# A change to a kernel

A Trainium2 kernel in Tile for eight cores. Each change is traced through the code before it is run; then its result is given, and at the end why.

## The inputs

From the reference program:

~~~python
kernel_name = 'mk_cond_resid_d1_seqx_r4_689616'
~~~

The reference program's inputs, by name, type and shape, before any split over the cores:

~~~text
x: bfloat16 [2, 1024, 256]
cond_1024: bfloat16 [2, 256]
L0_cond_w_q: bfloat16 [256, 256]
L0_cond_b_q: bfloat16 [256]
L0_cond_w_k: bfloat16 [256, 256]
L0_cond_b_k: bfloat16 [256]
L0_cond_w_v: bfloat16 [256, 256]
L0_cond_b_v: bfloat16 [256]
L0_cond_w_o: bfloat16 [256, 256]
L0_cond_b_o: bfloat16 [256]
L0_cond_w_f1: bfloat16 [256, 1024]
L0_cond_b_f1: bfloat16 [1024]
L0_cond_w_f2: bfloat16 [1024, 256]
L0_cond_b_f2: bfloat16 [256]
L0_cond_w_ada: bfloat16 [256, 1536]
L0_cond_b_ada: bfloat16 [1536]
~~~

## The kernel

This version passes the check below.

~~~python
import math
import numpy as np
import concourse.bass as bass
import concourse.mybir as mybir
from concourse.libnrt import (
    TRN2_NUM_CORES_PER_NODE,
    PhysicalAddress,
    get_dma_mask_from_physical,
    logical_to_physical_core_id,
)
from concourse.kernels.custom_comms.operand import DstId, remote_transfer
AF = mybir.ActivationFunctionType
OP = mybir.AluOpType
AX = mybir.AxisListType
BF = mybir.dt.bfloat16
F32 = mybir.dt.float32
NODE = TRN2_NUM_CORES_PER_NODE
D, H, HD, FF = 256, 16, 16, 1024
P = 128
EPS = 1e-7
MAXT = float(np.float32(1.0 - 1e-5))
A = float(np.arctanh(np.float64(MAXT)))
LNA2 = 2.0 * math.log(A)
def _beta(a, b):
    return math.exp(math.lgamma(a) + math.lgamma(b) - math.lgamma(a + b))
C = _beta(HD / 2, 0.5) / _beta(D / 2, 0.5)
LNC = math.log(C)
TINY = 1e-18
VW = HD + 1
KW = 2 * 256
KVW = KW + 2 * H * VW
WARM = 36
def input_shard_spec():
    return {
        "x": ("core_a", ("core_b", "hbm"), None),
        "cond_1024": ("core_a", None),
    }
def _engines(ps, pd, taken, n):
    free = get_dma_mask_from_physical(ps, pd) & ~taken
    mine = [e for e in range(16) if free >> e & 1][:n]
    assert len(mine) == n
    return sum(1 << e for e in mine)
def kernel(tc, ins, outs):
    nc = tc.nc
    V, S, G, T = nc.vector, nc.scalar, nc.gpsimd, nc.tensor
    x_d = ins["x"]
    cond_d = ins["cond_1024"]
    w = lambda n: ins["L0_cond_" + n]
    out_d = outs[0]
    from contextlib import ExitStack
    ctx = ExitStack()
    with ctx:
        cp = ctx.enter_context(tc.tile_pool(name="const", bufs=1))
        wp = ctx.enter_context(tc.tile_pool(name="work", bufs=2))
        pp = ctx.enter_context(tc.tile_pool(name="probs", bufs=3))
        ps_s = ctx.enter_context(tc.tile_pool(name="ps_s", bufs=2, space=bass.MemoryType.PSUM))
        ps_o = ctx.enter_context(tc.tile_pool(name="ps_o", bufs=1, space=bass.MemoryType.PSUM))
        ps_m = ctx.enter_context(tc.tile_pool(name="ps_m", bufs=2, space=bass.MemoryType.PSUM))
        xt = cp.tile([P, 2, D], BF, name="xt")
        xv = x_d[0].rearrange("(t p) d -> p t d", p=P)
        nc.sync.dma_start(out=xt[:], in_=xv)
        wada = cp.tile([P, 2, 6 * D], BF, name="wada")
        wada_v = w("w_ada").rearrange("(k p) n -> p k n", p=P)
        S.dma_start(out=wada[:, :, 0:512], in_=wada_v[:, :, 0:512])
        condT = cp.tile([P, 2], BF, name="condT")
        S.dma_start(out=condT[:], in_=cond_d.rearrange("o (k p) -> p (o k)", p=P))
        S.preload_act_table_set("natural_log_exp_and_others")
        bada_r = cp.tile([1, 6 * D], BF, name="bada_r")
        nc.sync.dma_start(out=bada_r[:], in_=w("b_ada").rearrange("(o n) -> o n", o=1))
        wkqv = cp.tile([P, 2, 3 * D], BF, name="wkqv")
        bkqv = cp.tile([1, 3 * D], BF, name="bkqv")
        for i, n in enumerate("kqv"):
            nc.sync.dma_start(out=wkqv[:, :, i * D : (i + 1) * D], in_=w("w_" + n).rearrange("(k p) n -> p k n", p=P))
        for i, n in enumerate("kqv"):
            nc.sync.dma_start(out=bkqv[:, i * D : (i + 1) * D], in_=w("b_" + n).rearrange("(o n) -> o n", o=1))
        wf1 = cp.tile([P, 2, FF], BF, name="wf1")
        nc.sync.dma_start(out=wf1[:], in_=w("w_f1").rearrange("(k p) n -> p k n", p=P))
        comb = cp.tile([P, 8, 512], BF, name="comb")
        nc.sync.dma_start(out=comb[:, :, 0:D], in_=w("w_f2").rearrange("(k p) n -> p k n", p=P))
        nc.sync.dma_start(out=wada[:, :, 512:1536], in_=wada_v[:, :, 512:1536])
        wo2 = cp.tile([P, 2, 512], BF, name="wo2")
        nc.sync.dma_start(out=wo2[:, :, 0:D], in_=w("w_o").rearrange("(k p) n -> p k n", p=P))
        bf1_r = cp.tile([1, FF], BF, name="bf1_r")
        nc.sync.dma_start(out=bf1_r[:], in_=w("b_f1").rearrange("(o n) -> o n", o=1))
        bo2 = cp.tile([P, 2, D], BF, name="bo2")
        nc.sync.dma_start(out=bo2[:, 0], in_=w("b_o").rearrange("(o n) -> o n", o=1).broadcast_to([P, D]))
        bf2 = cp.tile([P, 2, D], BF, name="bf2")
        nc.sync.dma_start(out=bf2[:, 0], in_=w("b_f2").rearrange("(o n) -> o n", o=1).broadcast_to([P, D]))
        ones = cp.tile([P, P], BF, name="ones")
        V.memset(ones[:], 1.0)
        ident = cp.tile([P, P], BF, name="ident")
        hmask = cp.tile([P, 8, P], BF, name="hmask")
        V.memset(ident[:], 1.0)
        V.memset(hmask[:], 1.0)
        G.affine_select(out=ident[:], in_=ident[:], compare_op=OP.is_equal, fill=0.0, base=0,
                        pattern=[[-1, P]], channel_multiplier=1)
        gath = cp.tile([P, 8, 2, D], BF, name="gath")
        V.memset(gath[:], 0.0)
        G.affine_select(out=hmask[:], in_=hmask[:], compare_op=OP.is_ge, fill=0.0, base=0,
                        pattern=[[-HD, 8], [0, P]], channel_multiplier=1)
        G.affine_select(out=hmask[:], in_=hmask[:], compare_op=OP.is_ge, fill=0.0, base=HD - 1,
                        pattern=[[HD, 8], [0, P]], channel_multiplier=-1)
        e4 = cp.tile([1, 4], BF, name="e4")
        V.memset(e4[:, 0:2], 0.0)
        V.memset(e4[:, 2:4], 1.0)
        sh4 = cp.tile([P, 2, 4], BF, name="sh4")
        V.memset(sh4[:], 0.0)
        recv = cp.tile([P, 3, KVW], BF, name="recv")
        kv = cp.tile([P, KVW], BF, name="kv")
        kT_loc = kv[:, 0:KW].rearrange("p (h n) -> p h n", h=2)
        v_loc = kv[:, KW:KVW].rearrange("p (c h e) -> p c h e", c=2, h=H)
        V.memset(v_loc[:, :, :, HD:VW], 1.0)
        def kT(c):
            if c < 2:
                return kT_loc[:, :, c * P : (c + 1) * P]
            d, cc = (c - 2) // 2, c % 2
            return recv[:, d, 0:KW].rearrange("p (h n) -> p h n", h=2)[:, :, cc * P : (cc + 1) * P]
        def vv(c):
            if c < 2:
                return v_loc[:, c]
            d, cc = (c - 2) // 2, c % 2
            return recv[:, d, KW:KVW].rearrange("p (c h e) -> p c h e", c=2, h=H)[:, cc]
        def small(name, shape):
            return wp.tile([P] + shape, F32, name=name)
        def act(out, in_, func, scale=1.0, bias=0.0, **kw):
            return S.activation(out, in_, func, bias=bias, scale=scale, **kw)
        tt, ts, stt = V.tensor_tensor, V.tensor_scalar, V.scalar_tensor_tensor
        def dot(in0, in1, accum, name, scale=1.0):
            j = wp.tile([P, D], F32, name=name)
            V.tensor_tensor_reduce(out=j[:], in0=in0, in1=in1, scale=scale, scalar=0.0, op0=OP.mult, op1=OP.add, accum_out=accum)
        def norm2(in_, accum, name, eng):
            if eng is S:
                j = wp.tile([P, D], F32, name=name)
                act(j[:], in_, AF.Square, accum_out=accum)
            else:
                dot(in_, in_, accum, name)
        with tc.collective(replica_groups=[list(range(8))], shared_outs=[recv[:], gath[:]], sems=3) as cc:
            sem_kv, sem_y0, sem_y1 = cc.sems
            sem_y = [sem_y0, sem_y1]
            manual = tc.manual_schedule(engines={mybir.EngineType.PE, mybir.EngineType.Activation, mybir.EngineType.DVE, mybir.EngineType.Pool})
            manual.__enter__()
            warm = ps_m.tile([P, P], F32, name="pm")
            for i in range(WARM):
                T.matmul(warm[:], lhsT=ones[:], rhs=ones[:], start=True, stop=True)
            bn = cp.tile([P, 2, 6], F32, name="bn1")
            mv = cp.tile([P, 2, 2], F32, name="mv1")
            x2 = cp.tile([P, 2], F32, name="x2")
            xc = cp.tile([P, 2, D], BF, name="xc")
            sm = small("lna", [12, 2])
            lnx, n1, d, L1, L2, e, vr, lnv, m1, lnM, w_, l2 = (sm[:, i, :] for i in range(12))
            rw = cp.tile([P, 2, 2], F32, name="rw")
            v_, si = rw[:, :, 0], rw[:, :, 1]
            for t in range(2):
                norm2(xt[:, t, :], x2[:, t : t + 1], "jx", S)
                V.bn_stats(out=bn[:, t, :], in_=xt[:, t, :])
            for t in range(2):
                V.bn_aggr(out=mv[:, t, :], in_=bn[:, t, :])
                ts(xc[:, t, :], xt[:, t, :], mv[:, t, 0:1], None, op0=OP.subtract)
            act(lnx, x2[:], AF.Ln, bias=TINY)
            act(n1, lnx, AF.Exp, scale=0.5)
            ts(d, n1, EPS, MAXT, op0=OP.max, op1=OP.min)
            act(L1, d, AF.Ln, scale=1.0, bias=1.0)
            act(L2, d, AF.Ln, scale=-1.0, bias=1.0)
            pT = ps_m.tile([P, 2, 2 * P], BF, name="pm")
            for t in range(2):
                for h in range(2):
                    T.transpose(pT[:, h, t * P : (t + 1) * P], xc[:, t, h * P : (h + 1) * P], ident[:])
            pa = ps_m.tile([P, 4], F32, name="pm")
            for j in (2, 3, 0, 1):
                for k in range(2):
                    T.matmul(pa[:, j : j + 1], lhsT=wada[:, k, j * P : (j + 1) * P], rhs=condT[:, k : k + 1], start=(k == 0), stop=False, skip_group_check=True)
                T.matmul(pa[:, j : j + 1], lhsT=bada_r[0:1, j * P : (j + 1) * P], rhs=ones[0:1, 0:1], start=False, stop=True, skip_group_check=True)
            sc1 = cp.tile([P, 2], F32, name="sc1")
            sh2c = cp.tile([P, 2], BF, name="sh2c")
            shsq = cp.tile([P, 2], BF, name="shsq")
            xcT = cp.tile([P, 2, 2 * P], BF, name="xcT")
            sqT = cp.tile([P, 2, 2 * P], BF, name="sqT")
            tt(out=L1, in0=L1, in1=L2, op=OP.subtract)
            V.reciprocal(L2, L1)
            ts(sc1[:], pa[:, 2:4], 1.0, None, op0=OP.add)
            stt(out=e, in0=n1, scalar=EPS, in1=L2, op0=OP.max, op1=OP.mult)
            V.tensor_copy(sh4[:, :, 0:2], pa[:, 0:2].unsqueeze(2).broadcast_to([P, 2, 2]))
            stt(out=vr, in0=e, scalar=4e-6, in1=e, op0=OP.mult, op1=OP.mult)
            ts(xcT[:, 0, :], pT[:, 0, :], sc1[:, 0:1], None, op0=OP.mult)
            act(xcT[:, 1, :], pT[:, 1, :], AF.Identity, scale=sc1[:, 1:2])
            tt(out=vr, in0=vr, in1=mv[:, :, 1], op=OP.add)
            act(lnv, vr, AF.Ln)
            act(v_, lnv, AF.Exp, scale=0.5)
            tt(out=shsq[:], in0=sh4[:, :, 0], in1=sh4[:, :, 0], op=OP.mult)
            ts(sh2c[:], sh4[:, :, 0], 2.0, None, op0=OP.mult)
            tt(out=sqT[:], in0=xcT[:], in1=xcT[:], op=OP.mult)
            rows4 = cp.tile([4, 3 * D], BF, name="rows4")
            for a, b in ((0, 512), (512, 768)):
                pr4 = ps_m.tile([4, b - a], F32, name="pm")
                for k in range(2):
                    T.matmul(pr4[:], lhsT=sh4[:, k, :], rhs=wkqv[:, k, a:b], start=(k == 0), stop=False)
                T.matmul(pr4[:], lhsT=e4[:], rhs=bkqv[:, a:b], start=False, stop=True)
                S.copy(rows4[:, a:b], pr4[:])
            pn = ps_m.tile([P, 5], F32, name="pm")
            for h in range(2):
                T.matmul(pn[:, 4:5], lhsT=ones[:], rhs=shsq[:, h : h + 1], start=(h == 0), stop=(h == 1))
            for t in range(2):
                for h in range(2):
                    T.matmul(pn[:, t : t + 1], lhsT=xcT[:, h, t * P : (t + 1) * P], rhs=sh2c[:, h : h + 1], start=(h == 0), stop=(h == 1))
            pKQ = [ps_o.tile([P, 512], F32, name=f"O{t}") for t in range(2)]
            pV = ps_s.tile([P, 2, D], F32, name="s")
            pys = [(pKQ[0][:], 0, 0, 512), (pV[:, 0], 0, 512, 768), (pKQ[1][:], 1, 0, 512), (pV[:, 1], 1, 512, 768)]
            for h in range(2):
                T.matmul(pn[:, 2:3], lhsT=sqT[:, h, 0:P], rhs=ones[:, 0:1], start=(h == 0), stop=(h == 1))
            for h in range(2):
                T.matmul(pn[:, 3:4], lhsT=sqT[:, h, P : 2 * P], rhs=ones[:, 0:1], start=(h == 0), stop=(h == 1))
            for i, (o, t, a, b) in enumerate(pys):
                for k in range(2):
                    T.matmul(o, lhsT=xcT[:, k, t * P : (t + 1) * P], rhs=wkqv[:, k, a:b], start=(k == 0 and i != 3), stop=False, skip_group_check=True)
            s12 = cp.tile([P, 5], F32, name="s12")
            V.tensor_copy(s12[:], pn[:])
            stt(out=m1, in0=v_, scalar=s12[:, 4:5], in1=s12[:, 0:2], op0=OP.mult, op1=OP.add)
            tt(out=m1, in0=m1, in1=v_, op=OP.mult)
            tt(out=m1, in0=m1, in1=s12[:, 2:4], op=OP.add)
            act(lnM, m1, AF.Ln, bias=TINY)
            stt(out=l2, in0=lnM, scalar=-LNA2, in1=lnv, op0=OP.add, op1=OP.max)
            act(si, l2, AF.Exp, scale=0.5)
            hl = cp.tile([P, 2, 2, 2], BF, name="hl")
            V.tensor_copy(hl[:, :, :, 0], rw[:])
            tt(out=hl[:, :, :, 1], in0=rw[:], in1=hl[:, :, :, 0], op=OP.subtract)
            prT = ps_m.tile([4, 2, P], BF, name="pm")
            for t in range(2):
                T.transpose(prT[:, t, :], hl[:, t].rearrange("p a b -> p (a b)"), ident[:])
            rowsT = cp.tile([4, 2, P], BF, name="rowsT")
            V.tensor_copy(rowsT[:], prT[:])
            ts(l2, l2, -2.0 * LNC, None, op0=OP.add)
            for o, t, a, b in pys:
                T.matmul(o, lhsT=rowsT[:, t, :], rhs=rows4[:, a:b], start=False, stop=True, skip_group_check=True)
            qm = [cp.tile([P, 2, 8, P], BF, name=f"qm{t}") for t in range(2)]
            qT = [cp.tile([P, 2, P], BF, name=f"qT{t}") for t in range(2)]
            src = {(t, n): (pKQ[t][:] if n == 2 else pV[:, t]) for t in range(2) for n in (1, 2)}
            hsv, fac = {}, {}
            for t in range(2):
                for n in (1, 2):
                    hsv[t, n] = (cp.tile([P, n * D], BF, name=f"sq{t}{n}"), cp.tile([P, n, H], F32, name=f"hs{t}{n}"),
                                 cp.tile([P, n], F32, name=f"tot{t}{n}"), cp.tile([P, n, H], F32, name=f"f{t}{n}"))
            def h_sq(t, n):
                act(hsv[t, n][0][:], src[t, n], AF.Square)
            def h_red(t, n):
                sq, hs, tot, f = hsv[t, n]
                V.tensor_reduce(out=hs[:].rearrange("p a h -> p (a h)"), in_=sq[:].rearrange("p (g e) -> p g e", e=HD), axis=AX.X, op=OP.add)
                V.tensor_reduce(out=tot[:], in_=hs[:], axis=AX.X, op=OP.add)
            def h_ln(t, n):
                sq, hs, tot, f = hsv[t, n]
                act(hs[:], hs[:], AF.Ln, scale=1.0 / (A * A), bias=TINY)
                act(tot[:], tot[:], AF.Ln, scale=1.0 / (A * A * C * C), bias=TINY)
            def h_max(t, n):
                sq, hs, tot, f = hsv[t, n]
                stt(out=hs[:], in0=hs[:], scalar=l2[:, t : t + 1], in1=tot[:].unsqueeze(2).broadcast_to([P, n, H]), op0=OP.max, op1=OP.max)
            def h_exp(t, n):
                sq, hs, tot, f = hsv[t, n]
                act(f[:], hs[:], AF.Exp, scale=-0.5)
            def h_mul(out, t, n, a):
                tt(out=out, in0=src[t, n][:, a * D : (a + 1) * D].rearrange("p (h e) -> p h e", h=H),
                   in1=hsv[t, n][3][:, a, :].unsqueeze(2).broadcast_to([P, H, HD]), op=OP.mult)
            kq = [cp.tile([P, 2, H, HD], BF, name=f"kq{t}") for t in range(2)]
            def h_tr(t, a):
                pq = ps_m.tile([P, 2, P], BF, name="pm")
                for h in range(2):
                    T.transpose(pq[:, h, :], kq[t][:, a].rearrange("p h e -> p (h e)")[:, h * P : (h + 1) * P], ident[:])
                return pq
            def mask(eng, t, hg):
                half, h0 = hg // 2, (hg % 2) * 4
                eng.tensor_tensor(out=qm[t][:, half, h0 : h0 + 4], in0=qT[t][:, half].unsqueeze(1).broadcast_to([P, 4, P]), in1=hmask[:, h0 : h0 + 4], op=OP.mult)
            h_sq(0, 2)
            h_red(0, 2)
            h_sq(0, 1)
            h_sq(1, 2)
            h_ln(0, 2)
            h_red(0, 1)
            h_max(0, 2)
            h_exp(0, 2)
            h_sq(1, 1)
            h_mul(kq[0][:, 0], 0, 2, 0)
            h_mul(kq[0][:, 1], 0, 2, 1)
            pk = h_tr(0, 0)
            pq = h_tr(0, 1)
            h_red(1, 2)
            h_ln(0, 1)
            S.copy(kT_loc[:, :, 0:P], pk[:])
            S.copy(qT[0][:], pq[:])
            h_ln(1, 2)
            mask(V, 0, 0)
            h_max(0, 1)
            h_exp(0, 1)
            h_max(1, 2)
            h_exp(1, 2)
            mask(V, 0, 1)
            mask(G, 0, 2)
            mask(G, 0, 3)
            h_mul(v_loc[:, 0, :, 0:HD], 0, 1, 0)
            O = [None, None]
            def scores(t, c, half):
                sp = ps_s.tile([P, 2, 512], F32, name="s")
                for j in range(2):
                    T.matmul(sp[:, j, :], lhsT=kT(c)[:, half, :], rhs=qm[t][:, half, 4 * j : 4 * j + 4, :].rearrange("p h q -> p (h q)"), start=True, stop=True)
                return sp
            def probs(sp):
                pt = pp.tile([P, 2, 4, P], BF, name="pt")
                act(pt[:].rearrange("p c h q -> p c (h q)"), sp[:], AF.Exp, scale=0.25)
                return pt
            def values(t, c, half, pt):
                if O[t] is None:
                    O[t] = ps_o.tile([P, H * VW], F32, name=f"O{t}")
                for hh in range(8):
                    hd = half * 8 + hh
                    T.matmul(O[t][:, hd * VW : (hd + 1) * VW], lhsT=pt[:, hh // 4, hh % 4, :], rhs=vv(c)[:, hd, :],
                             start=(c == 0 and hd == 0), stop=(c == 7), skip_group_check=True)
            def second_half():
                h_mul(kq[1][:, 0], 1, 2, 0)
                h_red(1, 1)
                pk = h_tr(1, 0)
                h_ln(1, 1)
                S.copy(kT_loc[:, :, P : 2 * P], pk[:])
                h_max(1, 1)
                yield
                h_exp(1, 1)
                h_mul(v_loc[:, 1, :, 0:HD], 1, 1, 0)
                exchange()
                h_mul(kq[1][:, 1], 1, 2, 1)
                pq = h_tr(1, 1)
                V.tensor_copy(qT[1][:], pq[:])
                yield
                for hg in range(4):
                    mask(V, 1, hg)
                    yield
            def exchange():
                for arm in tc.SwitchCoreId([mybir.EngineType.Pool], n=NODE):
                    ps = arm.pa.phys
                    taken, transfers = 0, []
                    for d in (1, 2, 3):
                        pd = ps ^ d
                        e = _engines(ps, pd, taken, 5)
                        taken |= e
                        pa_ = PhysicalAddress.from_phys(pd)
                        transfers.append(remote_transfer(dst_ids=[DstId(rid=pa_.rid, pnc=pa_.pnc)], dma_engine_mask=e,
                                                         remote_sem=sem_kv.sem, src=kv[:], dst=recv[:, d - 1, :]))
                    cc.remote_dma_fused(transfers)
                cc.wait_inc(sem_kv, 15, acquire=[recv[:]])
            wk = {}
            def weights():
                def spread(src, n, name):
                    o = cp.tile([P, n, P], BF, name=name)
                    G.tensor_copy(o[:], src.unsqueeze(2).broadcast_to([P, n, P]))
                    return o
                condB = spread(condT[:], 2, "condB")
                def adaB(c0, name, bias=0.0):
                    pb = ps_m.tile([P, D], F32, name="pm")
                    for k in range(2):
                        T.matmul(pb[:], lhsT=condB[:, k, :], rhs=wada[:, k, c0 : c0 + D], start=(k == 0), stop=False)
                    T.matmul(pb[:], lhsT=ones[0:1, :], rhs=bada_r[0:1, c0 : c0 + D], start=False, stop=True)
                    o = cp.tile([P, D], BF, name=name)
                    ts(o[:], pb[:], bias, None, op0=OP.add)
                    return o
                gaB = adaB(512, "gaB")
                yield
                wk["scB"] = adaB(1024, "scB", 1.0)
                yield
                wk["gmB"] = gmB = adaB(1280, "gmB")
                yield
                G.tensor_tensor(out=wo2[:, :, D:512], in0=wo2[:, :, 0:D], in1=gaB[:].unsqueeze(1).broadcast_to([P, 2, D]), op=OP.mult)
                G.tensor_tensor(out=bo2[:, 1], in0=bo2[:, 0], in1=gaB[:], op=OP.mult)
                G.tensor_tensor(out=bf2[:, 1], in0=bf2[:, 0], in1=gmB[:], op=OP.mult)
                pc = ps_m.tile([P, 16], F32, name="pm")
                for h in range(2):
                    cs = slice(768 + h * P, 768 + (h + 1) * P)
                    for k in range(2):
                        T.matmul(pc[:, h : h + 1], lhsT=wada[:, k, cs], rhs=condT[:, k : k + 1], start=(k == 0), stop=False, skip_group_check=True)
                    T.matmul(pc[:, h : h + 1], lhsT=bada_r[0:1, cs], rhs=ones[0:1, 0:1], start=False, stop=True, skip_group_check=True)
                for c in range(8):
                    T.matmul(pc[:, 2 + c : 3 + c], lhsT=bf1_r[0:1, c * P : (c + 1) * P], rhs=ones[0:1, 0:1], start=True, stop=True, skip_group_check=True)
                cols = cp.tile([P, 10], BF, name="cols")
                V.tensor_copy(cols[:], pc[:, 0:10])
                shc, b1c = cols[:, 0:2], cols[:, 2:10]
                yield
                shB = spread(shc, 2, "shB")
                b1B = spread(b1c, 8, "b1B")
                for b in range(2):
                    pw = ps_m.tile([P, 4, 2, P], BF, name="pm")
                    for i in range(4):
                        for h in range(2):
                            T.transpose(pw[:, i, h, :], wf1[:, h, (b * 4 + i) * P : (b * 4 + i + 1) * P], ident[:])
                        if i % 2:
                            yield
                    V.tensor_copy(comb[:, b * 4 : (b + 1) * 4, D:512], pw[:].rearrange("p i h n -> p i (h n)"))
                W = wk["W"] = cp.tile([P, 2, 512], BF, name="W12G")
                for h in range(2):
                    pg = ps_m.tile([P, 512], F32, name="pm")
                    for c in range(8):
                        T.matmul(pg[:], lhsT=comb[:, c, D + h * P : D + (h + 1) * P], rhs=comb[:, c, :], start=(c == 0), stop=(c == 7))
                        if c % 2:
                            yield
                    V.tensor_copy(W[:, h, :], pg[:])
                b1W = wk["b1W"] = cp.tile([P, D], F32, name="b1W")
                pb = ps_m.tile([P, D], F32, name="pm")
                for c in range(8):
                    T.matmul(pb[:], lhsT=b1B[:, c, :], rhs=comb[:, c, 0:D], start=(c == 0), stop=(c == 7))
                    if c % 4 == 3:
                        yield
                V.tensor_copy(b1W[:], pb[:])
                shW = wk["shW"] = cp.tile([P, D], F32, name="shW")
                pb = ps_m.tile([P, D], F32, name="pm")
                for k in range(2):
                    T.matmul(pb[:], lhsT=shB[:, k, :], rhs=W[:, k, 0:D], start=(k == 0), stop=(k == 1))
                V.tensor_copy(shW[:], pb[:])
                yield
                pv = ps_m.tile([P, 2, 2], F32, name="pm")
                for h in range(2):
                    for k in range(2):
                        T.matmul(pv[:, h, 0:1], lhsT=W[:, k, D + h * P : D + (h + 1) * P], rhs=cols[:, k : k + 1], start=(k == 0), stop=(k == 1), skip_group_check=True)
                    for c in range(8):
                        T.matmul(pv[:, h, 1:2], lhsT=comb[:, c, D + h * P : D + (h + 1) * P], rhs=cols[:, 2 + c : 3 + c], start=(c == 0), stop=(c == 7), skip_group_check=True)
                Wx = wk["Wx"] = cp.tile([P, 2, 3], BF, name="Wx")
                ts(Wx[:, :, 0], shc, 2.0, None, op0=OP.mult)
                ts(Wx[:, :, 1:3], pv[:], 2.0, None, op0=OP.mult)
                kr = cp.tile([P, 2, 3], F32, name="kr")
                tt(out=kr[:], in0=Wx[:], in1=shc.unsqueeze(2).broadcast_to([P, 2, 3]), op=OP.mult)
                krb = cp.tile([P, 4], BF, name="krb")
                krf = cp.tile([P, 4], F32, name="krf")
                tt(out=krf[:, 0:3], in0=kr[:, 0, :], in1=kr[:, 1, :], op=OP.add)
                j8 = cp.tile([P, 8], F32, name="j8")
                V.tensor_tensor_reduce(out=j8[:], in0=b1c, in1=b1c, scale=1.0, scalar=0.0, op0=OP.mult, op1=OP.add, accum_out=krf[:, 3:4])
                V.tensor_copy(krb[:], krf[:])
                yield
                pk = ps_m.tile([P, 4], F32, name="pm")
                T.matmul(pk[:], lhsT=ones[:], rhs=krb[:], start=True, stop=True)
                kc = wk["kc"] = cp.tile([P, 4], F32, name="kc")
                ts(kc[:, 0:2], pk[:, 0:2], 0.5, None, op0=OP.mult)
                V.tensor_copy(kc[:, 2:4], pk[:, 2:4])
            def mobius(z, ss, xu2, x2_, omx2):
                c = lambda i: z[:, i : i + 1]
                yield
                act(z[:, 0:2], ss, AF.Ln, bias=TINY)
                stt(out=c(2), in0=c(0), scalar=LNA2, in1=c(1), op0=OP.max, op1=OP.subtract)
                yield
                act(c(3), c(2), AF.Exp, scale=-0.5, bias=LNA2 / 2)
                act(c(4), c(1), AF.Exp, scale=-0.5)
                act(c(5), c(3), AF.Exp, scale=-2.0)
                ts(c(5), c(5), 1.0, None, op0=OP.add)
                V.reciprocal(c(6), c(5))
                ts(c(7), c(6), 2.0, -1.0, op0=OP.mult, op1=OP.add)
                tt(out=c(8), in0=c(7), in1=c(4), op=OP.mult)
                tt(out=c(9), in0=c(7), in1=c(7), op=OP.mult)
                ts(c(10), c(8), xu2, 1.0, op0=OP.mult, op1=OP.add)
                stt(out=c(11), in0=c(9), scalar=x2_, in1=c(10), op0=OP.mult, op1=OP.add)
                tt(out=c(12), in0=c(10), in1=c(9), op=OP.add)
                tt(out=c(13), in0=c(8), in1=omx2, op=OP.mult)
                ts(c(11), c(11), EPS, None, op0=OP.max)
                V.reciprocal(c(14), c(11))
                ts(c(15), c(9), -1.0, 1.0, op0=OP.mult, op1=OP.add)
                return [c(12), c(13), c(11), c(14), c(15)]
            omx = cp.tile([P, 2], F32, name="omx")
            ts(omx[:], x2[:], -1.0, 1.0, op0=OP.mult, op1=OP.add)
            def epilogue(t):
                last = t == 1
                Q = S if last else V
                X = xt[:, t, :]
                def psum(shape, dt=F32):
                    if last:
                        return ps_s.tile(shape, dt, name="s")
                    return ps_m.tile(shape, dt, name="pm")
                Ov = O[t][:].rearrange("p (h e) -> p h e", h=H)
                lz = small("lz", [H])
                act(lz[:], Ov[:, :, HD], AF.Ln)
                sqo = wp.tile([P, H, HD], F32, name="sqo")
                act(sqo[:], Ov[:, :, 0:HD], AF.Square)
                ho = small("ho", [3, H])
                V.tensor_reduce(out=ho[:, 0], in_=sqo[:], axis=AX.X, op=OP.add)
                yield
                act(ho[:, 0], ho[:, 0], AF.Ln, scale=1.0 / (A * A), bias=TINY)
                stt(out=ho[:, 1], in0=lz[:], scalar=2.0, in1=ho[:, 0], op0=OP.mult, op1=OP.max)
                fo = small("fo", [H])
                yield
                act(fo[:], ho[:, 1], AF.Exp, scale=-0.5)
                o = wp.tile([P, H, HD], BF, name="o")
                tt(out=o[:], in0=Ov[:, :, 0:HD], in1=fo[:].unsqueeze(2).broadcast_to([P, H, HD]), op=OP.mult)
                tt(out=ho[:, 2], in0=ho[:, 0], in1=ho[:, 1], op=OP.subtract)
                so = small("so", [2])
                yield
                act(ho[:, 2], ho[:, 2], AF.Exp, accum_out=so[:, 0:1])
                act(so[:, 0:1], so[:, 0:1], AF.Ln, bias=TINY)
                ts(so[:, 0:1], so[:, 0:1], 2 * LNC, None, op0=OP.max)
                yield
                act(so[:, 1:2], so[:, 0:1], AF.Exp, scale=-0.5)
                ov = o[:].rearrange("p h e -> p (h e)")
                po = psum([P, 2, P], BF)
                for h in range(2):
                    T.transpose(po[:, h, :], ov[:, h * P : (h + 1) * P], ident[:])
                oT = wp.tile([P, 2, P], BF, name="oT")
                V.tensor_copy(oT[:], po[:])
                pw = psum([P, 512])
                for k in range(2):
                    T.matmul(pw[:], lhsT=oT[:, k, :], rhs=wo2[:, k, :], start=(k == 0), stop=(k == 1))
                ss = small("ssa", [3])
                u = wp.tile([P, D], F32, name="u")
                stt(out=u[:], in0=pw[:, D:512], scalar=so[:, 1:2], in1=bo2[:, 1], op0=OP.mult, op1=OP.add)
                yo = wp.tile([P, D], F32, name="yo")
                stt(out=yo[:], in0=pw[:, 0:D], scalar=so[:, 1:2], in1=bo2[:, 0], op0=OP.mult, op1=OP.add)
                norm2(u[:], ss[:, 1:2], "j1", Q)
                norm2(yo[:], ss[:, 0:1], "j2", Q)
                dot(X, u[:], ss[:, 2:3], "j3", 2.0)
                z = small("za", [16])
                al, be, den, rec, omy = yield from mobius(z, ss[:, 0:2], ss[:, 2:3], x2[:, t : t + 1], omx[:, t : t + 1])
                num = wp.tile([P, D], F32, name="num")
                if last:
                    act(num[:], X, AF.Identity, scale=al)
                else:
                    ts(num[:], X, al, None, op0=OP.mult)
                stt(out=num[:], in0=u[:], scalar=be, in1=num[:], op0=OP.mult, op1=OP.add)
                g = small("lnb", [24])
                c = lambda i: g[:, i : i + 1]
                tt(out=c(0), in0=omy, in1=omx[:, t : t + 1], op=OP.mult)
                ts(c(0), c(0), rec, 1.0 - 1e-6, op0=OP.mult, op1=OP.min)
                yield
                act(c(1), c(0), AF.Ln, scale=-1.0, bias=1.0)
                act(c(2), c(1), AF.Exp, scale=0.5)
                ts(c(3), c(2), MAXT, None, op0=OP.min)
                yield
                act(c(4), c(3), AF.Ln, scale=1.0, bias=1.0)
                act(c(5), c(3), AF.Ln, scale=-1.0, bias=1.0)
                tt(out=c(2), in0=c(2), in1=den, op=OP.mult)
                tt(out=c(4), in0=c(4), in1=c(5), op=OP.subtract)
                V.reciprocal(c(5), c(4))
                tt(out=c(6), in0=c(2), in1=c(5), op=OP.mult)
                ts(c(7), c(0), -1.0, 1.0, op0=OP.mult, op1=OP.add)
                st2 = small("bn2", [6])
                mv2 = small("mv2", [2])
                V.bn_stats(out=st2[:], in_=num[:])
                V.bn_aggr(out=mv2[:], in_=st2[:])
                xs = wp.tile([P, D], BF, name="xs")
                stt(out=xs[:], in0=num[:], scalar=mv2[:, 0:1], in1=wk["scB"][:], op0=OP.subtract, op1=OP.mult)
                stt(out=c(8), in0=c(6), scalar=4e-6, in1=c(6), op0=OP.mult, op1=OP.mult)
                tt(out=c(8), in0=c(8), in1=mv2[:, 1:2], op=OP.add)
                yield
                act(c(9), c(8), AF.Ln)
                act(c(10), c(9), AF.Exp, scale=0.5)
                pm2 = psum([P, 2, P], BF)
                for h in range(2):
                    T.transpose(pm2[:, h, :], xs[:, h * P : (h + 1) * P], ident[:])
                xsT = wp.tile([P, 2, P], BF, name="xsT")
                V.tensor_copy(xsT[:], pm2[:])
                pf = psum([P, 512])
                for k in range(2):
                    T.matmul(pf[:], lhsT=xsT[:, k, :], rhs=wk["W"][:, k, :], start=(k == 0), stop=(k == 1))
                px = ps_m.tile([P, 3], F32, name="pm")
                for k in range(2):
                    T.matmul(px[:], lhsT=xsT[:, k, :], rhs=wk["Wx"][:, k, :], start=(k == 0), stop=(k == 1))
                q2 = small("q2", [4])
                norm2(xs[:], q2[:, 0:1], "j1", Q)
                dot(pf[:, D:512], xs[:], q2[:, 1:2], "j2")
                vi, kc = c(10), wk["kc"]
                stt(out=g[:, 11:13], in0=kc[:, 0:2], scalar=vi, in1=px[:, 0:2], op0=OP.mult, op1=OP.add)
                stt(out=g[:, 11:13], in0=g[:, 11:13], scalar=vi, in1=q2[:, 0:2], op0=OP.mult, op1=OP.add)
                yield
                act(c(13), c(11), AF.Ln, bias=TINY)
                stt(out=c(13), in0=c(13), scalar=-LNA2, in1=c(9), op0=OP.add, op1=OP.max)
                yield
                act(c(14), c(13), AF.Exp, scale=0.5)
                stt(out=c(15), in0=kc[:, 2:3], scalar=vi, in1=px[:, 2:3], op0=OP.mult, op1=OP.add)
                zz = wp.tile([P, D], F32, name="zz")
                stt(out=zz[:], in0=wk["shW"][:], scalar=vi, in1=pf[:, 0:D], op0=OP.mult, op1=OP.add)
                stt(out=c(16), in0=kc[:, 3:4], scalar=c(14), in1=c(15), op0=OP.mult, op1=OP.add)
                stt(out=c(16), in0=c(16), scalar=c(14), in1=c(12), op0=OP.mult, op1=OP.add)
                yield
                act(c(17), c(16), AF.Ln, scale=1.0 / (A * A), bias=TINY)
                tt(out=c(17), in0=c(17), in1=c(13), op=OP.max)
                yield
                act(c(18), c(17), AF.Exp, scale=-0.5)
                stt(out=zz[:], in0=wk["b1W"][:], scalar=c(14), in1=zz[:], op0=OP.mult, op1=OP.add)
                gz = wp.tile([P, D], F32, name="gz")
                tt(out=gz[:], in0=zz[:], in1=wk["gmB"][:], op=OP.mult)
                ss = small("ssb", [4])
                u2 = wp.tile([P, D], F32, name="u2")
                stt(out=u2[:], in0=gz[:], scalar=c(18), in1=bf2[:, 1], op0=OP.mult, op1=OP.add)
                f2 = wp.tile([P, D], F32, name="f2")
                stt(out=f2[:], in0=zz[:], scalar=c(18), in1=bf2[:, 0], op0=OP.mult, op1=OP.add)
                norm2(u2[:], ss[:, 1:2], "j1", Q)
                norm2(f2[:], ss[:, 0:1], "j2", Q)
                dot(num[:], u2[:], ss[:, 2:3], "j3", 2.0)
                tt(out=ss[:, 3:4], in0=ss[:, 2:3], in1=rec, op=OP.mult)
                z = small("zb", [16])
                al2, be2, den2, rec2, _ = yield from mobius(z, ss[:, 0:2], ss[:, 3:4], c(7), c(0))
                tt(out=al2, in0=al2, in1=rec, op=OP.mult)
                nn = wp.tile([P, D], F32, name="nn")
                if last:
                    act(nn[:], num[:], AF.Identity, scale=al2)
                else:
                    ts(nn[:], num[:], al2, None, op0=OP.mult)
                stt(out=nn[:], in0=u2[:], scalar=be2, in1=nn[:], op0=OP.mult, op1=OP.add)
                stt(out=gath[:, 0, t, :], in0=nn[:], scalar=rec2, in1=X, op0=OP.mult, op1=OP.add)
            def send(t):
                for arm in tc.SwitchCoreId([mybir.EngineType.Pool], n=2 * NODE):
                    rank = arm.logical % 8
                    ps = arm.pa.phys
                    pd = logical_to_physical_core_id(arm.logical - rank, arm.node_id_4, trn_type="TRN2")
                    if rank:
                        pa_ = PhysicalAddress.from_phys(pd)
                        cc.remote_dma_fused([remote_transfer(dst_ids=[DstId(rid=pa_.rid, pnc=pa_.pnc)],
                                                             dma_engine_mask=_engines(ps, pd, 0, 8),
                                                             remote_sem=sem_y[t].sem, src=gath[:, 0, t], dst=gath[:, rank, t])])
                    else:
                        cc.wait_inc(sem_y[t], 7 * 8, acquire=[gath[:]])
                ov = out_d.rearrange("b (r t p) d -> p (b r) t d", t=2, p=P)
                nc.sync.dma_start(out=ov[:, :, t], in_=gath[:, :, t])
            import itertools
            steps = [(t, c, half) for t in range(2) for c in range(8) for half in range(2)]
            side = [itertools.chain(second_half(), weights()), epilogue(0)]
            nxt = scores(*steps[0])
            next(side[0])
            for i, st in enumerate(steps):
                cur, nxt = nxt, scores(*steps[i + 1]) if i + 1 < len(steps) else None
                pt = probs(cur)
                for _ in range(2 if i < 16 else 1):
                    next(side[0], None)
                if i == 16:
                    for _ in side[0]:
                        pass
                if i >= 16:
                    next(side[1], None)
                values(*st, pt)
            manual.__exit__(None, None, None)
            for _ in side[1]:
                pass
            for _ in epilogue(1):
                pass
            send(0)
            send(1)
~~~

## The check

Each version is built for the chip and then run in the instruction-level simulator with its race detector on. The run must end, and the outputs must be finite and agree with the reference within bounds. A version can fail by a data race, a semaphore race, a deadlock, NaN or inf, wrong values, a read of memory that it has not written, or a refusal by the build. The simulator fills memory that was never written with NaN and refuses most reads of bytes that still belong to an earlier tile. Tile gives a tile its slot at its first write; tiles of one tag take their slots in the order in which the code first writes them, while other ready work may be reordered; a deadlock over slots is found when the kernel is built. The race detector takes semaphore waits and drains, with what follows from them, as order. Queue order serves between TensorE's matmuls and transposes, except in the row-tile case below; on another engine it does not order a compute instruction's write after an earlier compute instruction's read, whatever the distance. It also counts as data races, when nothing orders them, two engines on one PSUM bank and 32-partition quadrant, reads included; two matmuls from different row tiles of one tiling mode into one bank and quadrant; and two Pool instructions in which different Q7 cores both read or both write the same 16 partitions, the cores being counted from each operand's start partition. A wait on an engine's compute instruction covers its earlier compute instructions. Most reads of SBUF or PSUM bytes last written under another tensor's name are refused, padding included.

## Change 1, to the kernel above

~~~diff
--- before.py
+++ after.py
@@ -27,9 +27,8 @@
 LNC = math.log(C)
 TINY = 1e-18
 VW = HD + 1
-KW = 2 * 256
-KVW = KW + 2 * H * VW
-WARM = 36
+KW = 2 * 128
+KVW = KW + H * VW
 def input_shard_spec():
     return {
         "x": ("core_a", ("core_b", "hbm"), None),
@@ -56,17 +55,16 @@
         ps_s = ctx.enter_context(tc.tile_pool(name="ps_s", bufs=2, space=bass.MemoryType.PSUM))
         ps_o = ctx.enter_context(tc.tile_pool(name="ps_o", bufs=1, space=bass.MemoryType.PSUM))
         ps_m = ctx.enter_context(tc.tile_pool(name="ps_m", bufs=2, space=bass.MemoryType.PSUM))
+        S.preload_act_table_set("natural_log_exp_and_others")
         xt = cp.tile([P, 2, D], BF, name="xt")
-        xv = x_d[0].rearrange("(t p) d -> p t d", p=P)
-        nc.sync.dma_start(out=xt[:], in_=xv)
+        nc.sync.dma_start(out=xt[:], in_=x_d[0].rearrange("(t p) d -> p t d", p=P))
         wada = cp.tile([P, 2, 6 * D], BF, name="wada")
         wada_v = w("w_ada").rearrange("(k p) n -> p k n", p=P)
-        S.dma_start(out=wada[:, :, 0:512], in_=wada_v[:, :, 0:512])
+        nc.sync.dma_start(out=wada[:, :, 0:512], in_=wada_v[:, :, 0:512])
         condT = cp.tile([P, 2], BF, name="condT")
         S.dma_start(out=condT[:], in_=cond_d.rearrange("o (k p) -> p (o k)", p=P))
-        S.preload_act_table_set("natural_log_exp_and_others")
         bada_r = cp.tile([1, 6 * D], BF, name="bada_r")
-        nc.sync.dma_start(out=bada_r[:], in_=w("b_ada").rearrange("(o n) -> o n", o=1))
+        S.dma_start(out=bada_r[:], in_=w("b_ada").rearrange("(o n) -> o n", o=1))
         wkqv = cp.tile([P, 2, 3 * D], BF, name="wkqv")
         bkqv = cp.tile([1, 3 * D], BF, name="bkqv")
         for i, n in enumerate("kqv"):
@@ -94,32 +92,27 @@
         V.memset(hmask[:], 1.0)
         G.affine_select(out=ident[:], in_=ident[:], compare_op=OP.is_equal, fill=0.0, base=0,
                         pattern=[[-1, P]], channel_multiplier=1)
-        gath = cp.tile([P, 8, 2, D], BF, name="gath")
-        V.memset(gath[:], 0.0)
         G.affine_select(out=hmask[:], in_=hmask[:], compare_op=OP.is_ge, fill=0.0, base=0,
                         pattern=[[-HD, 8], [0, P]], channel_multiplier=1)
         G.affine_select(out=hmask[:], in_=hmask[:], compare_op=OP.is_ge, fill=0.0, base=HD - 1,
                         pattern=[[HD, 8], [0, P]], channel_multiplier=-1)
+        gath = cp.tile([P, 8, 2, D], BF, name="gath")
+        G.memset(gath[:], 0.0)
         e4 = cp.tile([1, 4], BF, name="e4")
         V.memset(e4[:, 0:2], 0.0)
         V.memset(e4[:, 2:4], 1.0)
         sh4 = cp.tile([P, 2, 4], BF, name="sh4")
         V.memset(sh4[:], 0.0)
-        recv = cp.tile([P, 3, KVW], BF, name="recv")
-        kv = cp.tile([P, KVW], BF, name="kv")
-        kT_loc = kv[:, 0:KW].rearrange("p (h n) -> p h n", h=2)
-        v_loc = kv[:, KW:KVW].rearrange("p (c h e) -> p c h e", c=2, h=H)
-        V.memset(v_loc[:, :, :, HD:VW], 1.0)
+        recv = [cp.tile([P, 3, KVW], BF, name=f"recv{t}") for t in range(2)]
+        kv = [cp.tile([P, KVW], BF, name=f"kv{t}") for t in range(2)]
+        for t in range(2):
+            V.memset(kv[t][:, KW:KVW].rearrange("p (h e) -> p h e", h=H)[:, :, HD:VW], 1.0)
+        def chunk(c):
+            return kv[c][:] if c < 2 else recv[(c - 2) // 3][:, (c - 2) % 3]
         def kT(c):
-            if c < 2:
-                return kT_loc[:, :, c * P : (c + 1) * P]
-            d, cc = (c - 2) // 2, c % 2
-            return recv[:, d, 0:KW].rearrange("p (h n) -> p h n", h=2)[:, :, cc * P : (cc + 1) * P]
+            return chunk(c)[:, 0:KW].rearrange("p (h n) -> p h n", h=2)
         def vv(c):
-            if c < 2:
-                return v_loc[:, c]
-            d, cc = (c - 2) // 2, c % 2
-            return recv[:, d, KW:KVW].rearrange("p (c h e) -> p c h e", c=2, h=H)[:, cc]
+            return chunk(c)[:, KW:KVW].rearrange("p (h e) -> p h e", h=H)
         def small(name, shape):
             return wp.tile([P] + shape, F32, name=name)
         def act(out, in_, func, scale=1.0, bias=0.0, **kw):
@@ -134,14 +127,22 @@
                 act(j[:], in_, AF.Square, accum_out=accum)
             else:
                 dot(in_, in_, accum, name)
-        with tc.collective(replica_groups=[list(range(8))], shared_outs=[recv[:], gath[:]], sems=3) as cc:
-            sem_kv, sem_y0, sem_y1 = cc.sems
-            sem_y = [sem_y0, sem_y1]
+        with tc.collective(replica_groups=[list(range(8))], shared_outs=[recv[0][:], recv[1][:], gath[:]], sems=4) as cc:
+            sem_kv, sem_y = cc.sems[0:2], cc.sems[2:4]
             manual = tc.manual_schedule(engines={mybir.EngineType.PE, mybir.EngineType.Activation, mybir.EngineType.DVE, mybir.EngineType.Pool})
             manual.__enter__()
-            warm = ps_m.tile([P, P], F32, name="pm")
-            for i in range(WARM):
-                T.matmul(warm[:], lhsT=ones[:], rhs=ones[:], start=True, stop=True)
+            warm = ps_s.tile([P, P], F32, name="s")
+            def spin(n):
+                for i in range(n):
+                    T.matmul(warm[:], lhsT=ones[:], rhs=ones[:], start=True, stop=True)
+            spin(26)
+            def wf1_transposes(part):
+                pw = ps_s.tile([P, 8, 2, P], BF, name="s")
+                for i in range(8):
+                    for h in range(2):
+                        T.transpose(pw[:, i, h, :], wf1[:, h, i * P : (i + 1) * P], ident[:])
+                for i in (0, 2, 4, 6):
+                    S.copy(comb[:, i : i + 2, D:512], pw[:, i : i + 2].rearrange("p i h n -> p i (h n)"))
             bn = cp.tile([P, 2, 6], F32, name="bn1")
             mv = cp.tile([P, 2, 2], F32, name="mv1")
             x2 = cp.tile([P, 2], F32, name="x2")
@@ -182,13 +183,29 @@
             V.tensor_copy(sh4[:, :, 0:2], pa[:, 0:2].unsqueeze(2).broadcast_to([P, 2, 2]))
             stt(out=vr, in0=e, scalar=4e-6, in1=e, op0=OP.mult, op1=OP.mult)
             ts(xcT[:, 0, :], pT[:, 0, :], sc1[:, 0:1], None, op0=OP.mult)
-            act(xcT[:, 1, :], pT[:, 1, :], AF.Identity, scale=sc1[:, 1:2])
+            ts(xcT[:, 1, :], pT[:, 1, :], sc1[:, 1:2], None, op0=OP.mult)
             tt(out=vr, in0=vr, in1=mv[:, :, 1], op=OP.add)
             act(lnv, vr, AF.Ln)
             act(v_, lnv, AF.Exp, scale=0.5)
             tt(out=shsq[:], in0=sh4[:, :, 0], in1=sh4[:, :, 0], op=OP.mult)
             ts(sh2c[:], sh4[:, :, 0], 2.0, None, op0=OP.mult)
             tt(out=sqT[:], in0=xcT[:], in1=xcT[:], op=OP.mult)
+            spin(8)
+            pn = ps_m.tile([P, 5], F32, name="pm")
+            for h in range(2):
+                T.matmul(pn[:, 4:5], lhsT=ones[:], rhs=shsq[:, h : h + 1], start=(h == 0), stop=(h == 1))
+            for t in range(2):
+                for h in range(2):
+                    T.matmul(pn[:, t : t + 1], lhsT=xcT[:, h, t * P : (t + 1) * P], rhs=sh2c[:, h : h + 1], start=(h == 0), stop=(h == 1))
+            for t in range(2):
+                for h in range(2):
+                    T.matmul(pn[:, 2 + t : 3 + t], lhsT=sqT[:, h, t * P : (t + 1) * P], rhs=ones[:, 0:1], start=(h == 0), stop=(h == 1))
+            pKQ = [ps_o.tile([P, 512], F32, name=f"O{t}") for t in range(2)]
+            pV = ps_s.tile([P, 2, D], F32, name="s")
+            pys = [(pKQ[0][:], 0, 0, 512), (pV[:, 0], 0, 512, 768), (pKQ[1][:], 1, 0, 512), (pV[:, 1], 1, 512, 768)]
+            for i, (o, t, a, b) in enumerate(pys):
+                for k in range(2):
+                    T.matmul(o, lhsT=xcT[:, k, t * P : (t + 1) * P], rhs=wkqv[:, k, a:b], start=(k == 0 and i != 3), stop=False, skip_group_check=True)
             rows4 = cp.tile([4, 3 * D], BF, name="rows4")
             for a, b in ((0, 512), (512, 768)):
                 pr4 = ps_m.tile([4, b - a], F32, name="pm")
@@ -196,22 +213,6 @@
                     T.matmul(pr4[:], lhsT=sh4[:, k, :], rhs=wkqv[:, k, a:b], start=(k == 0), stop=False)
                 T.matmul(pr4[:], lhsT=e4[:], rhs=bkqv[:, a:b], start=False, stop=True)
                 S.copy(rows4[:, a:b], pr4[:])
-            pn = ps_m.tile([P, 5], F32, name="pm")
-            for h in range(2):
-                T.matmul(pn[:, 4:5], lhsT=ones[:], rhs=shsq[:, h : h + 1], start=(h == 0), stop=(h == 1))
-            for t in range(2):
-                for h in range(2):
-                    T.matmul(pn[:, t : t + 1], lhsT=xcT[:, h, t * P : (t + 1) * P], rhs=sh2c[:, h : h + 1], start=(h == 0), stop=(h == 1))
-            pKQ = [ps_o.tile([P, 512], F32, name=f"O{t}") for t in range(2)]
-            pV = ps_s.tile([P, 2, D], F32, name="s")
-            pys = [(pKQ[0][:], 0, 0, 512), (pV[:, 0], 0, 512, 768), (pKQ[1][:], 1, 0, 512), (pV[:, 1], 1, 512, 768)]
-            for h in range(2):
-                T.matmul(pn[:, 2:3], lhsT=sqT[:, h, 0:P], rhs=ones[:, 0:1], start=(h == 0), stop=(h == 1))
-            for h in range(2):
-                T.matmul(pn[:, 3:4], lhsT=sqT[:, h, P : 2 * P], rhs=ones[:, 0:1], start=(h == 0), stop=(h == 1))
-            for i, (o, t, a, b) in enumerate(pys):
-                for k in range(2):
-                    T.matmul(o, lhsT=xcT[:, k, t * P : (t + 1) * P], rhs=wkqv[:, k, a:b], start=(k == 0 and i != 3), stop=False, skip_group_check=True)
             s12 = cp.tile([P, 5], F32, name="s12")
             V.tensor_copy(s12[:], pn[:])
             stt(out=m1, in0=v_, scalar=s12[:, 4:5], in1=s12[:, 0:2], op0=OP.mult, op1=OP.add)
@@ -223,6 +224,8 @@
             hl = cp.tile([P, 2, 2, 2], BF, name="hl")
             V.tensor_copy(hl[:, :, :, 0], rw[:])
             tt(out=hl[:, :, :, 1], in0=rw[:], in1=hl[:, :, :, 0], op=OP.subtract)
+            wf1_transposes(0)
+            spin(8)
             prT = ps_m.tile([4, 2, P], BF, name="pm")
             for t in range(2):
                 T.transpose(prT[:, t, :], hl[:, t].rearrange("p a b -> p (a b)"), ident[:])
@@ -231,6 +234,19 @@
             ts(l2, l2, -2.0 * LNC, None, op0=OP.add)
             for o, t, a, b in pys:
                 T.matmul(o, lhsT=rowsT[:, t, :], rhs=rows4[:, a:b], start=False, stop=True, skip_group_check=True)
+            def exchange(t):
+                for arm in tc.SwitchCoreId([mybir.EngineType.Pool], n=NODE):
+                    ps = arm.pa.phys
+                    taken, transfers = 0, []
+                    for d in (1, 2, 3):
+                        pd = ps ^ d
+                        e = _engines(ps, pd, taken, 5)
+                        taken |= e
+                        pa_ = PhysicalAddress.from_phys(pd)
+                        transfers.append(remote_transfer(dst_ids=[DstId(rid=pa_.rid, pnc=pa_.pnc)], dma_engine_mask=e,
+                                                         remote_sem=sem_kv[t].sem, src=kv[t][:], dst=recv[t][:, d - 1, :]))
+                    cc.remote_dma_fused(transfers)
+                cc.wait_inc(sem_kv[t], 15, acquire=[recv[t][:]])
             qm = [cp.tile([P, 2, 8, P], BF, name=f"qm{t}") for t in range(2)]
             qT = [cp.tile([P, 2, P], BF, name=f"qT{t}") for t in range(2)]
             src = {(t, n): (pKQ[t][:] if n == 2 else pV[:, t]) for t in range(2) for n in (1, 2)}
@@ -278,22 +294,25 @@
             h_sq(1, 1)
             h_mul(kq[0][:, 0], 0, 2, 0)
             h_mul(kq[0][:, 1], 0, 2, 1)
+            spin(24)
             pk = h_tr(0, 0)
             pq = h_tr(0, 1)
             h_red(1, 2)
             h_ln(0, 1)
-            S.copy(kT_loc[:, :, 0:P], pk[:])
+            S.copy(kT(0), pk[:])
             S.copy(qT[0][:], pq[:])
+            spin(12)
+            h_max(0, 1)
+            h_exp(0, 1)
             h_ln(1, 2)
             mask(V, 0, 0)
-            h_max(0, 1)
-            h_exp(0, 1)
+            mask(V, 0, 1)
+            mask(V, 0, 2)
+            mask(G, 0, 3)
+            h_mul(vv(0)[:, :, 0:HD], 0, 1, 0)
+            exchange(0)
             h_max(1, 2)
             h_exp(1, 2)
-            mask(V, 0, 1)
-            mask(G, 0, 2)
-            mask(G, 0, 3)
-            h_mul(v_loc[:, 0, :, 0:HD], 0, 1, 0)
             O = [None, None]
             def scores(t, c, half):
                 sp = ps_s.tile([P, 2, 512], F32, name="s")
@@ -313,35 +332,23 @@
                              start=(c == 0 and hd == 0), stop=(c == 7), skip_group_check=True)
             def second_half():
                 h_mul(kq[1][:, 0], 1, 2, 0)
+                pk = h_tr(1, 0)
                 h_red(1, 1)
-                pk = h_tr(1, 0)
+                V.tensor_copy(kT(1), pk[:])
+                yield
                 h_ln(1, 1)
-                S.copy(kT_loc[:, :, P : 2 * P], pk[:])
                 h_max(1, 1)
                 yield
                 h_exp(1, 1)
-                h_mul(v_loc[:, 1, :, 0:HD], 1, 1, 0)
-                exchange()
+                h_mul(vv(1)[:, :, 0:HD], 1, 1, 0)
+                exchange(1)
                 h_mul(kq[1][:, 1], 1, 2, 1)
                 pq = h_tr(1, 1)
                 V.tensor_copy(qT[1][:], pq[:])
                 yield
                 for hg in range(4):
                     mask(V, 1, hg)
-                    yield
-            def exchange():
-                for arm in tc.SwitchCoreId([mybir.EngineType.Pool], n=NODE):
-                    ps = arm.pa.phys
-                    taken, transfers = 0, []
-                    for d in (1, 2, 3):
-                        pd = ps ^ d
-                        e = _engines(ps, pd, taken, 5)
-                        taken |= e
-                        pa_ = PhysicalAddress.from_phys(pd)
-                        transfers.append(remote_transfer(dst_ids=[DstId(rid=pa_.rid, pnc=pa_.pnc)], dma_engine_mask=e,
-                                                         remote_sem=sem_kv.sem, src=kv[:], dst=recv[:, d - 1, :]))
-                    cc.remote_dma_fused(transfers)
-                cc.wait_inc(sem_kv, 15, acquire=[recv[:]])
+                yield
             wk = {}
             def weights():
                 def spread(src, n, name):
@@ -380,21 +387,12 @@
                 yield
                 shB = spread(shc, 2, "shB")
                 b1B = spread(b1c, 8, "b1B")
-                for b in range(2):
-                    pw = ps_m.tile([P, 4, 2, P], BF, name="pm")
-                    for i in range(4):
-                        for h in range(2):
-                            T.transpose(pw[:, i, h, :], wf1[:, h, (b * 4 + i) * P : (b * 4 + i + 1) * P], ident[:])
-                        if i % 2:
-                            yield
-                    V.tensor_copy(comb[:, b * 4 : (b + 1) * 4, D:512], pw[:].rearrange("p i h n -> p i (h n)"))
                 W = wk["W"] = cp.tile([P, 2, 512], BF, name="W12G")
                 for h in range(2):
                     pg = ps_m.tile([P, 512], F32, name="pm")
                     for c in range(8):
                         T.matmul(pg[:], lhsT=comb[:, c, D + h * P : D + (h + 1) * P], rhs=comb[:, c, :], start=(c == 0), stop=(c == 7))
-                        if c % 2:
-                            yield
+                        yield
                     V.tensor_copy(W[:, h, :], pg[:])
                 b1W = wk["b1W"] = cp.tile([P, D], F32, name="b1W")
                 pb = ps_m.tile([P, D], F32, name="pm")
@@ -615,7 +613,7 @@
             for i, st in enumerate(steps):
                 cur, nxt = nxt, scores(*steps[i + 1]) if i + 1 < len(steps) else None
                 pt = probs(cur)
-                for _ in range(2 if i < 16 else 1):
+                for _ in range(1 if i < 4 else 2):
                     next(side[0], None)
                 if i == 16:
                     for _ in side[0]:
~~~

### Trace

1. Hunks in order.
 - Constants: `KW = 2 * 128`, `KVW = KW + H * VW` = 256 + 272 = 528 columns per 128-token chunk; `WARM` is gone.
 - Head: the table preload comes first, the first `wada` piece moves to `nc.sync`, `bada_r` to the Activation queue.
 - `gath` zeroing goes to Pool.
 - `recv` and `kv` become two tiles each; `chunk` is new, and `kT` and `vv` now go through it.
 - Collective: `shared_outs` lists three buffers, `sems=4`.
 - `warm` moves from tag `pm` (pool `ps_m`) to tag `s` (pool `ps_s`); `spin(n)` writes it; `wf1_transposes` allocates another `s` tile.
 - `xcT[:, 1, :]` goes from Activation to DVE; `spin(8)` is added; `pn` and the `pKQ`/`pV` matmuls move ahead of `rows4`.
 - `wf1_transposes(0)` and `spin(8)` are added before `prT`.
 - `exchange(t)` is split by half; `spin(24)` and `spin(12)` are added, masks and maxima reordered.
 - `second_half`, `weights` and the side-generator pace change.

2. Indices of the exchanged chunks. `chunk(c)` for c = 2, 3, 4 gives `recv[0][:, 0..2]`; for c = 5, 6, 7 it gives `recv[1][:, 0..2]`. The K part is 2×128 columns, the V part 16×17 = 272, total 528, so source `kv[t][:]` and destination `recv[t][:, d - 1, :]` have equal shapes. All eight chunks are covered once; softmax sums do not depend on chunk order. Closed.

3. Are all bytes of `kv[t]` written before sending? For t = 0, `S.copy(kT(0), pk[:])` writes 0:256, the ones memset writes column 16 of each head, and `h_mul(vv(0)[:, :, 0:HD], 0, 1, 0)` writes the rest, all before `exchange(0)`. For t = 1, `V.tensor_copy(kT(1), pk[:])` and `h_mul(vv(1)...)` precede `exchange(1)`. Closed.

4. Semaphores. `cc.sems[0:2]` serve the two exchanges and `cc.sems[2:4]` the two sends. Each exchange receives from three peers on 5 engines each, matching `wait_inc(sem_kv[t], 15, ...)`; each semaphore is used once, so increments of one half cannot meet the wait of the other. Closed.

5. PSUM space. `s` slots are sized by `[P, 2, 512]` F32 = 4096 bytes, two banks; the new `[P, 8, 2, P]` BF tile is 8·2·128·2 = 4096 bytes, also two banks. Pools: 2×2 banks for `s`, 1+1 for `O0`/`O1`, 2 for `pm`, total 8. Space fits. The number of slots under tag `s`, however, is only two.

6. Which `s` tiles are alive, in the order of first write?
 - `warm = ps_s.tile([P, P], F32, name="s")`, first written by `spin(26)`: slot 0.
 - `pV = ps_s.tile([P, 2, D], F32, name="s")`, first written in the `pys` loop at i = 1: slot 1.
 - `pw = ps_s.tile([P, 8, 2, P], BF, name="s")` in `wf1_transposes(0)`, first written by its first transpose: a third tile, so one of the first two must be released.

7. Question: is `pV` released by then? Its accumulation ends with `T.matmul(o, lhsT=rowsT[:, t, :], rhs=rows4[:, a:b], start=False, stop=True, ...)`, which stands after `wf1_transposes(0)`. Its readers `h_sq(0, 1)`, `h_sq(1, 1)`, `h_mul(vv(0)...)` and, in `second_half`, `h_mul(vv(1)...)` come later still. The matmul needs `rowsT`, which comes from `prT` transposes on TensorE, also placed after `pw`. So `pV` cannot be released before `pw` is written.

8. Question: is `warm` released by then? Its accessors are all matmuls of `spin`:
 - `spin(26)` and the `spin(8)` before `pn` precede `pw`;
 - the `spin(8)` directly after `wf1_transposes(0)` follows it;
 - `spin(24)` before `pk = h_tr(0, 0)` and `spin(12)` after the `qT[0]` copy follow it as well.
 
 A Tile release depends on all accessors of the tile, so slot 0 becomes free only after the last matmul of `spin(12)`.

9. Could the later spins run ahead of `pw`? They need only `ones` and `warm`, so a free scheduler might hoist them. But the block runs under `tc.manual_schedule(engines={mybir.EngineType.PE, ...})`, entered just above `warm`, and `manual.__exit__` comes after the step loop. TensorE is in that set, so its instructions keep the written order: first transpose of `pw`, then the spins. No reordering is available to break the dependence.

10. The cycle is then: first transpose into `pw` waits for a slot; slot 0 waits for `spin(8)`, `spin(24)` and `spin(12)`; these stand behind that transpose on TensorE. Slot 1 waits for the `pV` row matmuls, which stand behind the same transpose. Both ways out are shut. No timing enters into this.

11. Comparison with the old code to check the counting: there `warm` used tag `pm`, was written once in a row, and had no later accessor, so its slot passed on at once. `pV` was the first `s` tile, and `scores(*steps[0])` the second. `scores(*steps[1])` could take the slot of the first score tile after `probs`. Two slots were enough; now `warm` occupies one over a span in which `pV` and `pw` are both needed.

12. Remaining places, briefly. `pm` order: `pn` is written first, then the two `pr4` tiles. The second `pr4` needs `pT`'s, `pa`'s or the first `pr4`'s slot; `pn` is read only by `V.tensor_copy(s12[:], pn[:])`, after them, but the first `pr4` is freed by `S.copy(rows4[:, a:b], pr4[:])`, which waits for nothing behind it on TensorE. Closed.

13. `xcT[:, 1, :]` by `ts` reads PSUM `pT` as its only tensor input with an SBUF scalar, legal for VectorE. `S.copy(comb[...])` reads bf16 PSUM and writes SBUF, also legal by the Trainium skill's PSUM page. `G.memset(gath[:], 0.0)` targets SBUF. Closed.

14. Generator pace: `kT(1)` is written in the first `next(side[0])`, ahead of `scores` for step 2. The `next` at i = 1 issues `vv(1)` and `exchange(1)`, ahead of `values` for step 2 and of the c = 5 scores. `weights` is drained at i = 16 before the first `next(side[1])`. Closed.

15. Weighing: the exchange split, shapes and semaphores hold. The `s` tag does not: three overlapping tiles on two slots, with both releases behind the waiting instruction on a manually ordered TensorE. This is certain on every schedule and would be met at build, before any simulated access. The forecast is a slot deadlock at `pw` in `wf1_transposes(0)`.

Verdict before the run: it deadlocks (chance of passing: 4 in 100).

### Result

The version deadlocked.

~~~text
concourse.bass_interp.DeadlockException: Deadlock detected!
Tile s_306 (needed by I-307, InstMatmult from kernel.py::143) is waiting for a slot of tag 's' (without tag= or offset=, a tile's tag is its name) of pool 'ps_s' (bufs=2); all of that tag's slots are held by s_169, s_275.
If the tiles on a line above must be live at the same time, raise bufs= for their tag or give some of them another tag.
Core 0, ins I-308, InstMatmult from kernel.py::143 deadlocked waiting for instruction I-307, InstMatmult from kernel.py::143 to start in instruction I-308
Core 0, ins I-309, InstMatmult from kernel.py::143 deadlocked waiting for instruction I-308, InstMatmult from kernel.py::143 to start in instruction I-309
Core 0, ins I-311, InstMatmult from kernel.py::143 deadlocked waiting for instruction I-310, InstMatmult from kernels/tile_own_0
~~~

## Trying a fix

Steps 6, 8 and 10 found it: `s_306` is `pw`, needed by I-307, the transpose at line 143; s_169 is `warm` and s_275 is `pV`, filling bufs=2. I-308 and I-309 queue behind. The message's last line is cut. `spin` must take a short-lived tile per call, so no later spin holds a slot over `pw`.

~~~diff
--- before.py
+++ after.py
@@ -132,6 +132,6 @@
             manual = tc.manual_schedule(engines={mybir.EngineType.PE, mybir.EngineType.Activation, mybir.EngineType.DVE, mybir.EngineType.Pool})
             manual.__enter__()
-            warm = ps_s.tile([P, P], F32, name="s")
             def spin(n):
+                warm = ps_s.tile([P, P], F32, name="s")
                 for i in range(n):
                     T.matmul(warm[:], lhsT=ones[:], rhs=ones[:], start=True, stop=True)
~~~

The tile of `spin(8)` before `pn` ends before `pw`, so `pw` takes its slot beside `pV`. The next spin waits only for the `comb` copies on Activation, which need nothing behind it on TensorE. The later spins and first scores pass that slot on until `vv(1)` frees `pV`. PSUM stays at eight banks. The remaining risk is a fault in the split exchange that the build stop hid. Chance of passing: 82 in 100.

The patched version passed the check.

The run confirms the slot fault gone and shows no second one in the split exchange; the patched version was not run on a chip. The patch cures the fault: the third tile now finds a released slot. In exchange, the `spin(8)` before `prT` must wait for the `comb` copies that release `pw`. The pass bears on the whole version, so no hunk is proven alone.

## Why change 1 failed

The deciding rule is Tile's, and the message confirms it: a tag owns `bufs` slots, and a slot passes on only after all accessors of its tile. Before the change, `warm` stood in `ps_m`, with all its matmuls ahead of the next `pm` tile, and no `pw` stood under `s`, so the two `s` slots sufficed.

On a chip. The build stops while the instructions are being ordered, so no program exists and nothing reaches a chip.

The trace in hindsight. The forecast was right; steps 6 to 10 decided it. Step 12 is false in "needs `pT`'s, `pa`'s or the first `pr4`'s slot": with two `pm` slots, `pn` and the first `pr4` already hold those that `pT` and `pa` left, so the choice is `pn`'s or the first `pr4`'s; its closing still holds. Step 9 rested on the meaning of `tc.manual_schedule`, whose code is not printed; the message, where I-308 waits for I-307 to start, agrees with it. The pass of the patched version supports the closings on semaphores, chunks and generator pace.

To carry over. When a tile made once is reused by calls scattered through a manually ordered kernel, count the tiles of its tag alive at each first write in between, taking each tile as alive until its last accessor. A count above `bufs` deadlocks only where every tile that could free a slot has an accessor that must wait for that first write. In the patched version `scores(*steps[1])` is written while `pV` and the first score tile are alive, and it passes, because the `probs` that frees the first score tile runs on Activation and waits for nothing behind that write on TensorE.
